# A change to a kernel

A Trainium2 kernel in raw Bass. Each change is traced through the code before it is run; then its result is given, and at the end why.

## The inputs

From the reference program:

~~~python
kernel_name = 'mk_gps_d2_gnn_r8_3cc87e'
~~~

The reference program's inputs, by name, type and shape:

~~~text
x: float32 [6250, 256]
src: int32 [100000]
dst: int32 [100000]
L0_gnn_W: float32 [4, 64, 256]
L0_gnn_att: float32 [4, 128]
L0_mix_Wqkv: float32 [768, 256]
L0_mix_ln1_g: float32 [256]
L0_mix_ln1_b: float32 [256]
L0_mix_W1: float32 [256, 256]
L0_mix_b1: float32 [256]
L0_mix_W2: float32 [256, 256]
L0_mix_b2: float32 [256]
L0_mix_ln2_g: float32 [256]
L0_mix_ln2_b: float32 [256]
L0_ffn_gate_w: float32 [256, 8]
L0_ffn_gate_b: float32 [8]
L0_ffn_w1: float32 [8, 256, 1024]
L0_ffn_b1: float32 [8, 1024]
L0_ffn_w2: float32 [8, 1024, 256]
L0_ffn_b2: float32 [8, 256]
L1_gnn_W: float32 [256, 256]
L1_gnn_att_src: float32 [1, 4, 64]
L1_gnn_att_dst: float32 [1, 4, 64]
L1_gnn_bias: float32 [256]
L1_mix_W_qk: float32 [2, 256, 256]
L1_mix_b_qk: float32 [2, 256]
L1_mix_W_v: float32 [256, 256]
L1_mix_b_v: float32 [256]
L1_mix_gamma: float32 [256]
L1_mix_beta: float32 [256]
L1_ffn_Wr: float32 [256, 8]
L1_ffn_br: float32 [8]
L1_ffn_W1: float32 [8, 256, 512]
L1_ffn_b1: float32 [8, 512]
L1_ffn_W2: float32 [8, 512, 256]
L1_ffn_b2: float32 [8, 256]
L1_ffn_gamma: float32 [256]
L1_ffn_beta: float32 [256]
~~~

## The kernel

This version passes the check below. Parts that the changes do not touch are left out, as marked.

~~~python
import concourse.bass as bass
from concourse import mybir
from contextlib import ExitStack
F32 = mybir.dt.float32
BF16 = mybir.dt.bfloat16
I32 = mybir.dt.int32
ALU = mybir.AluOpType
ACT = mybir.ActivationFunctionType
AX = mybir.AxisListType
N, E, D = 6250, 100000, 256
P, T = 125, 50
J = 125
C = E // J
CP, CK = 100, 8
BC = 40
# ... lines 16 to 19 left out
ZW = D + HEADS
# ... lines 21 to 24 left out
class Count:
    def __init__(self, e, sem):
        self.e, self.sem, self.n = e, sem, 0
    def next(self):
        self.n += 1
        return self.n
    def reset(self):
        if self.n:
            self.e.sem_inc(self.sem, -self.n)
            self.n = 0
# ... lines 35 to 40 left out
class Mem:
# ... lines 42 to 50 left out
    def sb(self, name, shape, dt=F32):
        return self.ctx.enter_context(self.nc.sbuf_tensor(f"{self.stage}_{name}", shape, dt))
    def ps(self, name, shape=(128, 512), dt=F32):
        return self.ctx.enter_context(self.nc.psum_tensor(f"{self.stage}_{name}", list(shape), dt))
    def sem(self, name):
        self.sems.append(self.nc.alloc_semaphore(f"{self.stage}_{name}"))
        return self.sems[-1]
# ... lines 58 to 73 left out
def edge_tables(nc, ed, const, src, dst, start_dram, X, x, zeros):
    ident, tri, iota, rowbase = const.ident, const.tri, const.iota, const.rowbase
    W = CK * J
    with Mem(nc, "et") as m:
# ... lines 78 to 81 left out
        ones = m.sb("ones", [CP, W])
# ... lines 83 to 103 left out
        loaded = m.sem("loaded")
        loaded2 = m.sem("loaded2")
        floaded = m.sem("floaded")
        ch = m.sem("ch")
# ... lines 108 to 119 left out
        stored = m.sem("stored")
# ... lines 121 to 354 left out
def norm_stats(nc, stage, X, mean, rstd, eps, row_stats=None):
# ... lines 356 to 358 left out
        ch, var_ready, sd_ready = m.sem("ch"), m.sem("var_ready"), m.sem("sd_ready")
# ... lines 360 to 396 left out
def gat_weights(nc, stage, w_in, w_out, att, wz):
    with Mem(nc, stage) as m:
        wo = m.sb("wo", [DO, HEADS, D])
        at = m.sb("at", [DO, 2 * HEADS])
        pw = m.ps("pw")
# ... lines 402 to 423 left out
def dense0(nc, const, ed, X, mean, rstd, wz, wkv, wq, zt, edt, edn, edge_ed, qT, kv):
    with Mem(nc, "d0") as m:
        xn = m.sb("xn", [P, 2, D])
        xT = m.sb("xT", [128, 2, 2, P])
# ... lines 428 to 432 left out
        pT = m.ps("pT")
        pz = m.ps("pz")
        pkv = [m.ps("pkv0"), m.ps("pkv1")]
        pq = [m.ps("pq0"), m.ps("pq1")]
        pacc = [m.ps("pacc0"), m.ps("pacc1")]
        ch = m.sem("ch")
        S = {n: [m.sem(n + "0"), m.sem(n + "1")] for n in
             ("xn_ready", "xn_free", "zr_ready", "zr_free", "zr_stored", "exps_ready", "exps_free", "k_ready", "k_free",
              "pkv_ready", "pkv_free", "pq_ready", "pq_free")}
# ... lines 442 to 448 left out
        with nc.Block() as block:
# ... lines 450 to 457 left out
                    e.sem_inc(S["xn_free"][par], 1)
# ... lines 459 to 462 left out
                    e.sem_inc(S["xn_free"][par], -1)
# ... lines 464 to 495 left out
                    e.sem_inc(S["xn_free"][par], 1)
# ... lines 497 to 503 left out
                    e.sem_inc(S["zr_free"][par], -1)
# ... lines 505 to 508 left out
                    e.sem_inc(S["pkv_ready"][par], -1)
# ... lines 510 to 517 left out
                    e.sem_inc(S["pq_ready"][par], -1)
# ... lines 519 to 522 left out
                    e.sem_inc(S["zr_free"][par], 1)
# ... lines 524 to 537 left out
                    e.sem_inc(S["zr_ready"][par], -1)
                    e.dma_start(zt_v[:, bass.ds(t * ZW, ZW)], zr[:, par, 0:ZW]).then_inc(S["zr_stored"][par], 16)
                    e.wait_ge(S["zr_stored"][par], 16)
                    e.sem_inc(S["zr_stored"][par], -16)
                    e.sem_inc(S["zr_free"][par], 1)
# ... lines 543 to 549 left out
            def _(e):
                t_ = nc.tensor
                e.sem_inc(pz_free, 1)
                for par in range(2):
                    e.sem_inc(S["pkv_free"][par], 1)
                    e.sem_inc(S["pq_free"][par], 1)
                def transposes(par):
                    e.wait_ge(S["xn_ready"][par], 1)
                    e.sem_inc(S["xn_ready"][par], -1)
# ... lines 559 to 578 left out
                    e.sem_inc(S["pkv_free"][par], -1)
# ... lines 580 to 583 left out
                    e.sem_inc(S["pq_free"][par], -1)
# ... lines 585 to 610 left out
def chunk_edge_inputs(nc, stage, ed, edt, edge_ed):
    with Mem(nc, stage) as m:
        fe = m.sb("fe", [CP, CK, HEADS])
        gathered, stored = m.counter("gathered"), m.sem("stored")
# ... lines 615 to 626 left out
def gat_edges(nc, stage, const, ed, zt, edge_ed, sums, slope):
    HW = J + 1
    W4 = HEADS * HW
    with Mem(nc, stage) as m:
# ... lines 631 to 644 left out
        NPO = 5
        po = [m.ps(f"po{i}") for i in range(NPO)]
        ch = m.sem("ch")
        S = {n: [m.sem(n + "0"), m.sem(n + "1")] for n in
             ("slot_free", "staged", "edv_ld", "edv_ready", "edv_free", "grp_ready", "oh_free", "out_ready", "out_free", "stored")}
# ... lines 650 to 694 left out
                            e.sem_inc(S["stored"][q % 2], -16)
# ... lines 696 to 823 left out
def gat_extras(nc, m, block, const, ed, sums, extras, extras_stored):
    R = m.sb("R", [CP, CK * GW])
# ... lines 826 to 835 left out
    pb = m.ps("pb")
    po = [m.ps(f"po{k}") for k in range(4)]
    ga = m.counter("ga")
    ch, m_ready, mt_ready, mg_ready, back = (m.sem(x) for x in ("ch", "m_ready", "mt_ready", "mg_ready", "back"))
# ... lines 840 to 949 left out
def gat_merge(nc, stage, const, ed, X, sums, extras, row_stats, zt=None, edn=None, slope=None):
# ... lines 951 to 953 left out
    with Mem(nc, stage) as m, Mem(nc, stage + "x") as mx_:
# ... lines 955 to 960 left out
        ch, df_ready, fac_ready, self_weighed, extras_stored = (m.sem(x) for x in ("ch", "df_ready", "fac_ready", "self_weighed", "extras_stored"))
        share_ready = m.sem("share_ready")
        S = {n: [m.sem(f"{n}{b}") for b in range(SL)] for n in ("ready", "self_ld", "self_free")}
# ... lines 964 to 972 left out
        with nc.Block() as block:
# ... lines 974 to 1028 left out
            def _(e):
                v = nc.vector
                c = Count(e, ch)
                def body(i, b, last):
# ... lines 1033 to 1038 left out
                    if zt is not None:
                        e.wait_ge(S["self_ld"][b], 16)
                        e.sem_inc(S["self_ld"][b], -16)
                        v.tensor_tensor(out=p3[2][:, :, ZW:GW], in0=p3[2][:, :, D:ZW], in1=gh(edn[:, bass.ds(s * (G * HEADS), G * HEADS)]), op=ALU.add).then_inc(ch, 1)
# ... lines 1043 to 1096 left out
def mix0(nc, const, X, mean, rstd, qT, kv, a):
    Q = 2
    NS = T // Q
    with Mem(nc, "m0") as m:
# ... lines 1101 to 1105 left out
        qs = m.sb("qs", [128, 2, Q * 2 * P])
# ... lines 1107 to 1113 left out
        xT = m.sb("xT", [128, 2, Q * P])
# ... lines 1115 to 1120 left out
        pT = m.ps("pT")
        ph = m.ps("ph")
        py = m.ps("py")
# ... lines 1124 to 1126 left out
        S = {n: [m.sem(n + "0"), m.sem(n + "1")] for n in ("qs_ready", "qs_free", "xn_ready", "xn_free", "var_ready", "rstd_ready")}
# ... lines 1128 to 1139 left out
        with nc.Block() as block:
            @block.gpsimd
            def _(e):
# ... lines 1143 to 1146 left out
                c.reset()
                for par in range(2):
                    e.sem_inc(S["qs_free"][par], 1)
                def queries(n, par):
                    e.wait_ge(S["qs_free"][par], 1)
                    e.sem_inc(S["qs_free"][par], -1)
                    g.tensor_copy(qs[:, par, :], qT[:, bass.ds(n * (Q * 2 * P), Q * 2 * P)]).then_inc(S["qs_ready"][par], 1)
                def deviation(n):
                    e.wait_ge(S["var_ready"][n], 1)
                    e.sem_inc(S["var_ready"][n], -1)
                    g.tensor_scalar(ms[:, n, :, 1], ms[:, n, :, 1], 1e-5, None, ALU.add).then_inc(s["pool_ch"], 1)
                    e.wait_ge(s["pool_ch"], 1)
                    e.sem_inc(s["pool_ch"], -1)
                    g.tensor_tensor(out=ms[:, n, :, 2], in0=ms[:, n, :, 1], in1=half[:, :], op=ALU.pow).then_inc(S["rstd_ready"][n], 1)
# ... lines 1161 to 1175 stand in the diff
                turn(0, 0, finish=False)
                with e.Fori(0, (NS - 3) // 2) as i:
                    turn(i * 2 + 1, 1)
                    turn(i * 2 + 2, 0)
                turn(NS - 2, 1, ahead=False)
                turn(NS - 1, 0, ahead=False, attend=False)
                turn(NS, 1, ahead=False, attend=False, middle=False)
            @block.tensor
            def _(e):
                t_ = nc.tensor
                e.sem_inc(s["pt_free"], 1)
                e.sem_inc(s["py_free"], 1)
                def attention(par):
# ... lines 1189 to 1192 left out
                    for q in range(Q):
                        for b in range(2):
                            ins = t_.matmul(pt[:P, q, b * 132:(b + 1) * 132], qs[:, par, (q * 2 + b) * P:(q * 2 + b + 1) * P], kv[:, b * 132:(b + 1) * 132], start=True, stop=True)
# ... lines 1196 to 1230 left out
            def _(e):
                A = nc.scalar
                c = Count(e, s["act_ch"])
                for par in range(2):
                    e.sem_inc(S["xn_free"][par], 1)
                def normed(n, par):
                    e.wait_ge(S["xn_free"][par], 1)
                    e.sem_inc(S["xn_free"][par], -1)
# ... lines 1239 to 1244 left out
                    ins.then_inc(S["xn_ready"][par], 1)
                    c.reset()
                def turn(n, par, ahead=True):
# ... lines 1248 to 1251 left out
                    A.activation(xT[:, :, :], pT[:, 0:2 * Q * P].rearrange("p (b n) -> p b n", b=2), ACT.Copy).then_inc(s["xT_ready"], 1)
# ... lines 1253 to 1268 left out
            def _(e):
                v = nc.vector
                c = Count(e, s["ch"])
                v.tensor_scalar(nmean[:, :], mean[:, :], -1.0, None, ALU.mult).then_inc(s["nm_ready"], 1)
# ... lines 1273 to 1287 left out
                def attend(par):
# ... lines 1289 to 1292 left out
                    v.tensor_scalar(den[:, :, :].rearrange("p q (b g) -> p q b g", b=2), p4[:, :, :, 128:132], 1e-6, None, ALU.add).then_inc(s["ch"], 1)
# ... lines 1294 to 1302 left out
                    e.wait_ge(S["xn_ready"][par], 1)
                    e.sem_inc(S["xn_ready"][par], -1)
                    v.tensor_tensor(out=u[:, :, :], in0=xn[:, par, :, :], in1=at[:, :, :], op=ALU.add).then_inc(s["ch"], 1)
                    e.wait_ge(s["ch"], c.next())
                    e.sem_inc(S["xn_free"][par], 1)
# ... lines 1308 to 1324 left out
                        v.tensor_tensor(out=u2[:, :, :], in0=py[:P, 0:Q * D].rearrange("p (q w) -> p q w", w=D), in1=x1b[:, 1 - par, :, :], op=ALU.add).then_inc(s["ch"], 1)
# ... lines 1326 to 1355 left out
def moe_gate(nc, const, X, mean, rstd, XN, gw, gb, bufx, slot_idx, back_idx, wgt):
    with Mem(nc, "mg") as m:
        xs = m.sb("xs", [P, 2, 2 * D])
        xT = m.sb("xT", [128, 2, 4 * P])
# ... lines 1360 to 1367 left out
        pT = [m.ps("pT0"), m.ps("pT1")]
# ... lines 1369 to 1373 left out
        S = {n: [m.sem(n + "0"), m.sem(n + "1")] for n in ("xn_ready", "pT_ready", "xT_ready", "pl_ready", "pl_free", "xs_free")}
        with nc.Block() as block:
            @block.vector
            def _(e):
# ... lines 1378 to 1381 left out
                def norm(n, par):
# ... lines 1383 to 1387 left out
                    ins.then_inc(S["xn_ready"][par], 1)
# ... lines 1389 to 1411 left out
                v.tensor_reduce(out=tk[:, 0, :], in_=te(lg), axis=AX.X, op=ALU.max).then_inc(s["ch"], 1)
                e.wait_ge(s["ch"], c.next())
                v.tensor_tensor(out=te(lg), in0=te(lg), in1=bc(tk[:, 0, :]), op=ALU.subtract).then_inc(s["ch"], 1)
# ... lines 1415 to 1418 left out
                v.tensor_reduce(out=tk[:, 0, :], in_=te(pr), axis=AX.X, op=ALU.add).then_inc(s["ch"], 1)
# ... lines 1420 to 1422 left out
                v.tensor_tensor(out=te(pr), in0=te(pr), in1=bc(tk[:, 0, :]), op=ALU.mult).then_inc(s["ch"], 1)
                e.wait_ge(s["ch"], c.next())
                v.tensor_reduce(out=tk[:, 0, :], in_=te(pr), axis=AX.X, op=ALU.max).then_inc(s["ch"], 1)
                e.wait_ge(s["ch"], c.next())
                v.tensor_tensor(out=te(oh), in0=te(pr), in1=bc(tk[:, 0, :]), op=ALU.is_equal).then_inc(s["ch"], 1)
                e.wait_ge(s["ch"], c.next())
                v.tensor_scalar(oh[:, :], oh[:, :], -float(NE), float(NE), ALU.mult, ALU.add).then_inc(s["ch"], 1)
                e.wait_ge(s["ch"], c.next())
                ib = const.iota[:P, 0:NE].unsqueeze(1).to_broadcast([P, T, NE])
                v.tensor_tensor(out=te(oh), in0=te(oh), in1=ib, op=ALU.add).then_inc(s["ch"], 1)
                e.wait_ge(s["ch"], c.next())
                v.tensor_reduce(out=tk[:, 1, :], in_=te(oh), axis=AX.X, op=ALU.min).then_inc(s["ch"], 1)
                e.wait_ge(s["ch"], c.next())
                v.tensor_tensor(out=et(ohT), in0=ib, in1=bc(tk[:, 1, :]), op=ALU.is_equal).then_inc(s["ch"], 1)
                e.wait_ge(s["ch"], c.next())
                v.tensor_tensor_scan(out=cum[:, :], data0=rm[:, :], data1=ohT[:, :], initial=0.0, op0=ALU.mult, op1=ALU.add).then_inc(s["ch"], 1)
                e.wait_ge(s["ch"], c.next())
                v.tensor_copy(tot[:, :], cum[:, :].rearrange("p (e t) -> p e t", e=NE)[:, :, T - 1]).then_inc(s["ch"], 1)
# ... lines 1441 to 1445 left out
                v.tensor_tensor(out=c3, in0=c3, in1=poff[:P, 0:NE].unsqueeze(2).to_broadcast([P, NE, T]), op=ALU.add).then_inc(s["ch"], 1)
                e.wait_ge(s["ch"], c.next())
                v.tensor_tensor(out=cum[:, :], in0=cum[:, :], in1=ohT[:, :], op=ALU.mult).then_inc(s["ch"], 1)
                e.wait_ge(s["ch"], c.next())
                v.tensor_reduce(out=tk[:, 2, :], in_=et(cum), axis=AX.X, op=ALU.add).then_inc(s["ch"], 1)
                e.wait_ge(s["ch"], c.next())
                v.tensor_scalar(tk[:, 3, :], tk[:, 2, :], float(CAP0), None, ALU.is_le).then_inc(s["ch"], 1)
                e.wait_ge(s["ch"], c.next())
                v.tensor_tensor(out=wgt[:, :], in0=tk[:, 0, :], in1=tk[:, 3, :], op=ALU.mult).then_inc(s["ch"], 1)
                e.wait_ge(s["ch"], c.next())
                v.tensor_scalar(tk[:, 4, :], tk[:, 2, :], float(CAP0), -1.0, ALU.min, ALU.add).then_inc(s["ch"], 1)
                e.wait_ge(s["ch"], c.next())
                v.scalar_tensor_tensor(tk[:, 4, :], tk[:, 1, :], float(ER), tk[:, 4, :], ALU.mult, ALU.add).then_inc(s["ch"], 1)
                e.wait_ge(s["ch"], c.next())
                v.tensor_copy(back_idx[:, :], tk[:, 4, :]).then_inc(s["ch"], 1)
                e.wait_ge(s["ch"], c.next())
                v.tensor_scalar(tk[:, 5, :], tk[:, 3, :], -OOB, OOB, ALU.mult, ALU.add).then_inc(s["ch"], 1)
                e.wait_ge(s["ch"], c.next())
                v.tensor_tensor(out=tk[:, 5, :], in0=tk[:, 5, :], in1=tk[:, 4, :], op=ALU.add).then_inc(s["ch"], 1)
                e.wait_ge(s["ch"], c.next())
                v.tensor_copy(slot_idx[:, :], tk[:, 5, :]).then_inc(s["ch"], 1)
# ... lines 1467 to 1485 left out
            def _(e):
                t_ = nc.tensor
# ... lines 1488 to 1491 left out
                    e.sem_inc(S["xn_ready"][par], -1)
# ... lines 1493 to 1523 left out
def moe_experts(nc, const, bufx, bufy, w1, w2, b1, b2):
    NF = F0 // 128
    R = 4 * P
    with Mem(nc, "me") as m:
# ... lines 1528 to 1532 left out
        xT = m.sb("xT", [128, 2, R])
        hT = m.sb("hT", [128, NF, R])
        yr = m.sb("yr", [P, 2, 4 * D])
        pT = [m.ps("pT0"), m.ps("pT1")]
        ph = [m.ps(f"ph{i}") for i in range(3)]
        py = [m.ps(f"py{i}") for i in range(2)]
# ... lines 1539 to 1551 left out
        with nc.Block() as block:
# ... lines 1553 to 1622 left out
            def _(e):
                a = nc.scalar
                def transposed(h):
                    for b in range(2):
# ... lines 1627 to 1630 left out
                        a.activation(xT[:, b, :], pT[b][:, 0:R], ACT.Copy).then_inc(xT_ready, 1)
                def half(x, h, last=False):
                    for f in range(NF):
                        e.wait_ge(ph_ready[f % 3], 1)
                        e.sem_inc(ph_ready[f % 3], -1)
                        a.activation(hT[:, f, :], ph[f % 3][:, 0:R], ACT.Relu, bias=b1s[:, bass.ds(x * NF + f, 1)]).then_inc(ph_free[f % 3], 1)
# ... lines 1637 to 1645 left out
            def _(e):
# ... lines 1647 to 1649 left out
                def body(x, p):
                    for h in range(2):
# ... lines 1652 to 1660 left out
                        e.drain().then_inc(S["y_ready"][h], 1)
# ... lines 1662 to 1672 left out
def moe_return(nc, X, bufy, back_idx, wgt):
    G = 5
    with Mem(nc, "mr") as m:
# ... lines 1676 to 1684 left out
        with nc.Block() as block:
# ... lines 1686 to 1695 left out
            def _(e):
# ... lines 1697 to 1700 left out
                def body(i, b, last):
# ... lines 1702 to 1722 left out
                    c.reset()
                c.reset()
                stage(0, 0)
                with e.Fori(0, n_steps // 2 - 1) as i:
                    body(i, 0, False)
                    body(i, 1, False)
# ... lines 1729 to 1744 stand in the diff
        zt_v = zt.rearrange("(p t) w -> p (t w)", t=T)
        with nc.Block() as block:
            @block.vector
            def _(e):
                v = nc.vector
                c = Count(e, ch)
                v.memset(VS[:, :].rearrange("p (t w) -> p t w", w=VW)[:, :, D:VW], 1.0).then_inc(ch, 1)
                e.wait_ge(ch, c.next())
                v.memset(kmax[:, :], -FLT_MAX).then_inc(ch, 1)
                e.wait_ge(ch, c.next())
                for par in range(2):
                    e.sem_inc(S["xn_free"][par], 1)
                c.reset()
                def norm(t, par):
                    e.wait_ge(S["xn_free"][par], 1)
                    e.sem_inc(S["xn_free"][par], -1)
                    v.tensor_scalar(xn[:, par, :], X[:, bass.ds(t * D, D)], mean[:, bass.ds(t, 1)], rstd[:, bass.ds(t, 1)],
                                    ALU.subtract, ALU.mult).then_inc(S["xn_ready"][par], 1)
                def keep(t, par):
                    e.wait_ge(S["pkv_ready"][par], 1)
                    e.sem_inc(S["pkv_ready"][par], -1)
                    k = KS[:, bass.ds(t * D, D)]
                    v.tensor_tensor(out=k, in0=pkv[par][:P, 0:D], in1=bkv[:, 0:D], op=ALU.add).then_inc(ch, 1)
                    e.wait_ge(ch, c.next())
                    v.tensor_tensor(out=VS[:, bass.ds(t * VW, D)], in0=pkv[par][:P, D:2 * D], in1=bkv[:, D:2 * D], op=ALU.add).then_inc(S["pkv_free"][par], 1)
                    v.tensor_tensor(out=kmax[:, :], in0=kmax[:, :], in1=k, op=ALU.max).then_inc(ch, 1)
                    e.wait_ge(ch, c.next())
                    c.reset()
# ... lines 1773 to 1781 left out
            def _(e):
                a = nc.scalar
                def transposed(par):
# ... lines 1785 to 1790 stand in the diff
                        transposed(1 - par)
                    e.wait_ge(pz_ready, 1)
                    e.sem_inc(pz_ready, -1)
                    e.wait_ge(S["zr_free"][par], 1)
                    e.sem_inc(S["zr_free"][par], -1)
# ... lines 1796 to 1811 stand in the diff
                    body(i * 2 + 1, 1)
                body(T - 2, 0)
                body(T - 1, 1, last=True)
                e.drain().then_inc(ed_done, 1)
            @block.gpsimd
            def _(e):
# ... lines 1818 to 1846 stand in the diff
                e.wait_ge(edst, 16)
                e.sem_inc(edst, -16)
            @block.tensor
            def _(e):
                t_ = nc.tensor
# ... lines 1852 to 1858 stand in the diff
                    for b in range(2):
                        ins = t_.transpose(pT[:, b * P:(b + 1) * P], xn[:, par, b * 128:(b + 1) * 128], const.ident[:P, :P])
                    ins.then_inc(pT_ready, 1)
                def body(par, last=False):
# ... lines 1863 to 1867 left out
                    e.sem_inc(pz_free, -1)
                    for b in range(2):
                        ins = t_.matmul(pz[:P, 0:ZW + HEADS], xT[:, par, b * P:(b + 1) * P], wz[:, b, :], start=b == 0, stop=b == 1)
# ... lines 1871 to 1886 stand in the diff
                    body(1)
                body(0)
                body(1, last=True)
def attend1(nc, const, KS, VS, kmax, gbeta, bn):
    with Mem(nc, "a1") as m:
# ... lines 1892 to 1900 left out
        pm = m.ps("pm")
        pb = m.ps("pb")
        pl = [m.ps("pl0"), m.ps("pl1")]
        ch, mt_ready, dg_ready, mb_ready, lam_ready, var_ready, sd_ready = (m.sem(x) for x in ("ch", "mt_ready", "dg_ready", "mb_ready", "lam_ready", "var_ready", "sd_ready"))
        S = {n: [m.sem(n + "0"), m.sem(n + "1")] for n in ("kd_ready", "kd_free", "ke_ready", "ke_free")}
        with nc.Block() as block:
# ... lines 1907 to 1932 left out
            def _(e):
                e.sem_inc(S["ke_free"][0], 1)
                e.sem_inc(S["ke_free"][1], 1)
                def body(t, par):
# ... lines 1937 to 1941 left out
                    e.drain().then_inc(S["kd_free"][par], 1)
# ... lines 1943 to 1947 left out
            def _(e):
# ... lines 1949 to 1960 left out
                v.tensor_copy(mb[:, :], pb[:P, 0:D]).then_inc(ch, 1)
# ... lines 1962 to 1986 left out
                for b in range(2):
                    v.reciprocal(rs[:, b, 2:3], rs[:, b, 1:2]).then_inc(ch, 1)
                    e.wait_ge(ch, c.next())
                    v.tensor_scalar(lam[:, b, :], lam[:, b, :], ag[:, b, 0:1], rs[:, b, 2:3], ALU.subtract, ALU.mult).then_inc(ch, 1)
                    e.wait_ge(ch, c.next())
# ... lines 1992 to 2002 stand in the diff
            @block.sync
            def _(e):
                e.dma_start(bs[:, :], bias.partition_broadcast(P)).then_inc(bias_ld, 16)
                for b in range(2):
                    e.sem_inc(S["q_free"][b], 1)
                def body(n, par):
# ... lines 2009 to 2018 stand in the diff
                    e.wait_ge(S["q_ld"][par], 32)
                    e.sem_inc(S["q_ld"][par], -32)
                    e.wait_ge(S["po_free"][par], 1)
# ... lines 2022 to 2036 stand in the diff
                    v.tensor_tensor(out=x3, in0=x3, in1=bs[:, :].unsqueeze(1).to_broadcast([P, 2, D]), op=ALU.add).then_inc(ch, 1)
                    e.wait_ge(ch, c.next())
                    e.wait_ge(S["po_ready"][par], 1)
                    e.sem_inc(S["po_ready"][par], -1)
                    e.sem_inc(S["q_free"][par], 1)
                    v.tensor_tensor(out=xt, in0=xt, in1=po[par][:P, 0:2 * D], op=ALU.add).then_inc(S["po_free"][par], 1)
                    c.reset()
                steps(e, T // 2, body)
def route1(nc, const, X, mean, rstd, XN, a, w1, w2, b1, b2):
    NF = F1 // 128
    with Mem(nc, "r1") as m:
# ... lines 2048 to 2054 left out
        wb = m.sb("wb", [128, 2])
# ... lines 2056 to 2061 left out
        with nc.Block() as block:
# ... lines 2063 to 2075 left out
            def _(e):
                t = nc.tensor
                e.wait_ge(s["xn_ready"], 1)
                e.sem_inc(s["xn_ready"], -1)
# ... lines 2080 to 2083 left out
                t.matmul(pmn[0:1, 0:D], const.ones[:P, 0:1], XN[:, (T - 1) * D:T * D], start=False, stop=True).then_inc(s["sum_ready"], 1)
# ... lines 2085 to 2096 left out
                t.matmul(pt[:, 2:4], const.ones[0:1, 0:128], sc[0:1, 8:10], start=True, stop=True).then_inc(s["wb_ready"], 1)
# ... lines 2098 to 2110 left out
            def _(e):
# ... lines 2112 to 2119 left out
                e.sem_inc(s["xn_ready"], 1)
# ... lines 2121 to 2199 left out
                e.wait_ge(s["wb_ready"], 1)
                e.sem_inc(s["wb_ready"], -1)
                v.tensor_copy(wb[:, :], pt[:, 2:4]).then_inc(s["ch"], 1)
# ... lines 2203 to 2205 left out
                for n in range(2):
                    v.tensor_scalar(w2[:, n, :, :], w2[:, n, :, :], wb[:, n:n + 1], None, ALU.mult).then_inc(s["ch"], 1)
                    e.wait_ge(s["ch"], c.next())
                    v.tensor_scalar(b2s[:, n, :], b2s[:, n, :], wb[:P, n:n + 1], None, ALU.mult).then_inc(s["ch"], 1)
# ... lines 2210 to 2213 left out
def ffn1(nc, const, X, XN, w1, w2, b1, b2, a, out):
    NF = F1 // 128
    with Mem(nc, "x1") as m:
        gb = m.sb("gb", [P, 2, D])
        xs = m.sb("xs", [P, 4 * D])
        xT = m.sb("xT", [128, 2, 4 * P])
# ... lines 2220 to 2225 left out
        pT = [m.ps("pT0"), m.ps("pT1")]
# ... lines 2227 to 2244 left out
        with nc.Block() as block:
            @block.gpsimd
            def _(e):
# ... lines 2248 to 2255 left out
                def deviation():
                    e.wait_ge(s["norm_ready"], 1)
                    e.sem_inc(s["norm_ready"], -1)
                    g.tensor_scalar(ms[:, :, 1], ms[:, :, 1], 1e-5, None, ALU.add).then_inc(s["g"], 1)
                    e.wait_ge(s["g"], 1)
                    e.sem_inc(s["g"], -1)
                    g.tensor_tensor(out=ms[:, :, 2], in0=ms[:, :, 1], in1=half[:, :], op=ALU.pow).then_inc(s["norm_done"], 1)
# ... lines 2263 to 2270 left out
            def _(e):
                t_ = nc.tensor
# ... lines 2273 to 2312 left out
            def _(e):
                A = nc.scalar
                def transposed(n):
                    for b in range(2):
                        e.wait_ge(S["pT_ready"][b], 1)
                        e.sem_inc(S["pT_ready"][b], -1)
                        A.activation(xT[:, b, 0:n * P], pT[b][:, 0:n * P], ACT.Copy).then_inc(s["xT_ready"], 1)
                def body(n, after):
                    for f in range(2 * NF):
                        e.wait_ge(ph_ready[f % 3], 1)
                        e.sem_inc(ph_ready[f % 3], -1)
                        A.activation(hT[:, f, 0:n * P], ph[f % 3][:, 0:n * P], ACT.Gelu, bias=b1[:, f // NF, f % NF:f % NF + 1]).then_inc(ph_free[f % 3], 1)
# ... lines 2325 to 2383 left out
class Const:
    def __init__(self, m):
# ... lines 2386 to 2389 left out
        self.ones = self.all[:, 384:512]
        self.rowbase = self.all[:, 512:512 + CK]
def const_table():
# ... lines 2393 to 2395 left out
    out[:, 128:256] = np.triu(np.ones((128, 128)), 1)
# ... lines 2397 to 2401 left out
def network(nc, a, out):
    dram = lambda n, shape, dt=F32: nc.dram_tensor(n, list(shape), dt).ap()
    start_dram = dram("start_dram", [C, J])
    zt = dram("zt", [N, ZW])
    edt = dram("edt", [N, HEADS])
    edge_ed = dram("edge_ed", [E + BC * J, HEADS])
    sums = dram("sums", [NB * P * BC, GW])
# ... lines 2409 to 2415 stand in the diff
        X = m.sb("X", [P, T * D])
        mean = m.sb("mean", [P, T])
        rstd = m.sb("rstd", [P, T])
        loaded = m.sem("loaded")
        with nc.Block() as block:
            @block.sync
            def _(e):
                e.dma_start(const.all[:, :], a["consts"][:, :]).then_inc(loaded, 16)
                e.wait_ge(loaded, 16)
                e.sem_inc(loaded, -16)
        zeros = [bufx.rearrange("(p r w) d -> p r (w d)", p=125, r=16), edge_ed.rearrange("(p r w) h -> p r (w h)", p=120, r=5)]
        edge_tables(nc, ed, const, a["src"], a["dst"], start_dram, X, a["x"], zeros)
        norm_stats(nc, "n0", X, mean, rstd, 1e-5)
        with Mem(nc, "l0") as l:
            edn = l.sb("edn", [P, T * HEADS])
            kv = l.sb("kv", [128, 2 * 132])
            with Mem(nc, "q") as mq:
                qT = mq.sb("qT", [128, T * 2 * P])
                wz = mq.sb("wz", [128, 2, ZW + HEADS])
                wkv = mq.sb("wkv", [128, 2, 2 * D])
                wq = mq.sb("wq", [128, 2, D])
                with nc.Block() as block:
                    @block.sync
                    def _(e):
                        w = a["mix_wqkv"].rearrange("(b i) o -> i b o", b=2)
                        e.dma_start(wq[:, :, :], w[:, :, 0:D]).then_inc(loaded, 16)
                        e.dma_start(wkv[:, :, :], w[:, :, D:3 * D]).then_inc(loaded, 16)
                        e.wait_ge(loaded, 32)
                        e.sem_inc(loaded, -32)
# ... lines 2445 to 2453 left out
        with Mem(nc, "f0") as l:
            back_idx = l.sb("back_idx", [P, T], I32)
            wgt = l.sb("wgt", [P, T])
            with Mem(nc, "f0g") as g:
# ... lines 2458 to 2461 left out
                with nc.Block() as block:
                    @block.sync
                    def _(e):
                        e.dma_start(gw[:, :, :], a["L0_ffn_gate_w"].rearrange("(b i) x -> i b x", b=2)).then_inc(loaded, 16)
                        e.dma_start(gb[:, :], a["L0_ffn_gate_b"].partition_broadcast(P)).then_inc(loaded, 16)
                        e.wait_ge(loaded, 32)
                        e.sem_inc(loaded, -32)
                moe_gate(nc, const, X, mean, rstd, XN, gw, gb, bufx, slot_idx, back_idx, wgt)
# ... lines 2470 to 2472 left out
        norm_stats(nc, "n2", X, mean, rstd, 1e-5)
        with Mem(nc, "l1") as l:
            edn = l.sb("edn", [P, T * HEADS])
            with Mem(nc, "l1m") as g:
# ... lines 2477 to 2483 stand in the diff
                gbeta = g.sb("gbeta", [128, 4])
                kmax = g.sb("kmax", [P, D])
                bn = g.sb("bn", [128, 2, D])
# ... lines 2487 to 2495 stand in the diff
                        e.dma_start(bq[:, :], a["mix1_bq"]).then_inc(loaded, 16)
                        e.dma_start(gbeta[:, :], a["mix1_gbeta"]).then_inc(loaded, 16)
# ... lines 2498 to 2506 stand in the diff
                row_stats = r.sb("row_stats", [P, T * 6])
                gat_merge(nc, "gm1", const, ed, X, sums, extras, row_stats, zt=zt, edn=edn, slope=0.2)
                norm_stats(nc, "n3", X, mean, rstd, 1e-5, row_stats)
        with Mem(nc, "f1") as l:
# ... lines 2511 to 2515 left out
            route1(nc, const, X, mean, rstd, XN, a, w1, w2, b1, b2)
            ffn1(nc, const, X, XN, w1, w2, b1, b2, a, out)
def kernel(**inputs):
    import numpy as _np
# ... lines 2520 to 2522 left out
    data = {k: _np.asarray(v) for k, v in inputs.items()}
    data["consts"] = const_table()
    data["mix_wqkv"] = _np.transpose(data.pop("L0_mix_Wqkv"))
    data["mix_w1"] = _np.transpose(data.pop("L0_mix_W1"))
    data["mix_w2"] = _np.transpose(data.pop("L0_mix_W2"))
    data["mix_b1"] = _np.transpose(data.pop("L0_mix_b1").reshape(2, 128))
# ... lines 2529 to 2534 stand in the diff
    att = [data.pop(n).reshape(HEADS, DO) for n in ("L1_gnn_att_src", "L1_gnn_att_dst")]
    data["gnn1_att"] = _np.transpose(_np.concatenate(att, 0))
    w = data.pop("L0_gnn_W")
    data["gnn0_w_in"] = _np.transpose(w, (2, 0, 1)).reshape(D, D)
    data["gnn0_w_out"] = _np.transpose(w, (1, 0, 2))
    att = data.pop("L0_gnn_att").reshape(HEADS, 2, DO)
    data["gnn0_att"] = _np.transpose(att, (2, 1, 0)).reshape(DO, 2 * HEADS)
    arrays, args = {}, {}
    for name, x in data.items():
        x = _np.ascontiguousarray(x)
# ... lines 2545 to 2550 left out
~~~

## The check

Each version is built for the chip and then run in the instruction-level simulator with its race detector on. The run must end, and the outputs must be finite and agree with the reference within bounds. A version can fail by a data race, a semaphore race, a deadlock, NaN or inf, wrong values, a read of memory that it has not written, or a refusal by the build. The simulator fills memory that was never written with NaN and refuses most reads of bytes that still belong to an earlier tile. The race detector takes semaphore waits and drains, with what follows from them, as order. Queue order serves between TensorE's matmuls and transposes, except in the row-tile case below; on another engine it does not order a compute instruction's write after an earlier compute instruction's read, whatever the distance. It also counts as data races, when nothing orders them, two engines on one PSUM bank and 32-partition quadrant, reads included; two matmuls from different row tiles of one tiling mode into one bank and quadrant; and two Pool instructions in which different Q7 cores both read or both write the same 16 partitions, the cores being counted from each operand's start partition. A wait on an engine's compute instruction covers its earlier compute instructions. Most reads of SBUF or PSUM bytes last written under another tensor's name are refused, padding included.

## Change 1, to the kernel above

~~~diff
--- before.py
+++ after.py
@@ -1161,15 +1161,15 @@
                 def turn(n, par, attend=True, finish=True, ahead=True, middle=True):
                     if ahead:
                         queries(n + 2, par)
+                    if attend:
+                        deviation(0)
+                    if finish:
+                        deviation(1)
                     if middle:
                         e.wait_ge(s["x1_for_sum"], 1)
                         e.sem_inc(s["x1_for_sum"], -1)
                         g.tensor_tensor(out=x1b[:, par, :, :], in0=x1[:, par, :, :], in1=both(2), op=ALU.add).then_inc(s["x1b_ready"], 1)
                         g.tensor_tensor(out=xpair(n), in0=xpair(n), in1=both(4), op=ALU.add).then_inc(s["xb_ready"], 1)
-                    if attend:
-                        deviation(0)
-                    if finish:
-                        deviation(1)
                 queries(0, 0)
                 queries(1, 1)
                 deviation(0)
@@ -1729,16 +1729,16 @@
                 body(n_steps // 2 - 1, 0, False)
                 body(n_steps // 2 - 1, 1, True)
 VW = D + 1
-def dense1(nc, const, ed, X, mean, rstd, wz, wqk, wv, bkv, bq, zt, edt, edn, edge_ed, KS, VS, kmax, q_dram):
+def dense1(nc, const, ed, X, mean, rstd, wz, wk, wv, bkv, zt, edt, edn, edge_ed, KS, VS, kmax, xT_dram):
     with Mem(nc, "d1") as m:
         xn = m.sb("xn", [P, 2, D])
         xT = m.sb("xT", [128, 2, 2 * P])
         zr = m.sb("zr", [P, 2, ZW + HEADS])
-        qs = m.sb("qs", [128, 2, 2 * P])
+        xo = m.sb("xo", [128, 2, 2 * P])
         pT = m.ps("pT")
-        pz, pkv, pq = m.ps("pz"), [m.ps("pkv0"), m.ps("pkv1")], [m.ps("pq0"), m.ps("pq1")]
+        pz, pkv = m.ps("pz"), [m.ps("pkv0"), m.ps("pkv1")]
         S = {n: [m.sem(n + "0"), m.sem(n + "1")] for n in
-             ("xn_ready", "xn_free", "zr_ready", "zr_free", "zr_stored", "pkv_ready", "pkv_free", "pq_ready", "pq_free", "q_ready", "q_stored", "q_free")}
+             ("xn_ready", "xn_free", "zr_ready", "zr_free", "zr_stored", "pkv_ready", "pkv_free", "xo_ready", "xo_stored", "xo_free")}
         pT_ready, xT_ready, ch, pz_ready, pz_free, ed_done, edst, row_ready = (
             m.sem(x) for x in ("pT_ready", "xT_ready", "ch", "pz_ready", "pz_free", "ed_done", "edst", "row_ready"))
         scattered = m.counter("scattered")
@@ -1785,6 +1785,9 @@
                     e.wait_ge(pT_ready, 1)
                     e.sem_inc(pT_ready, -1)
                     e.sem_inc(S["xn_free"][par], 1)
+                    e.wait_ge(S["xo_free"][par], 1)
+                    e.sem_inc(S["xo_free"][par], -1)
+                    a.activation(xo[:, par, :], pT[:, 0:2 * P], ACT.Copy).then_inc(S["xo_ready"][par], 1)
                     a.activation(xT[:, par, :], pT[:, 0:2 * P], ACT.Copy).then_inc(xT_ready, 1)
                 def body(t, par, last=False):
                     if not last:
@@ -1796,16 +1799,9 @@
                     a.activation(zr[:, par, :], pz[:P, 0:ZW + HEADS], ACT.Copy).then_inc(S["zr_ready"][par], 1)
                     a.activation(edn[:, bass.ds(t * HEADS, HEADS)], pz[:P, ZW:ZW + HEADS], ACT.Copy).then_inc(pz_free, 1)
                     e.drain().then_inc(row_ready, 1)
-                    e.wait_ge(S["pq_ready"][par], 1)
-                    e.sem_inc(S["pq_ready"][par], -1)
-                    e.wait_ge(S["q_free"][par], 1)
-                    e.sem_inc(S["q_free"][par], -1)
-                    a.activation(qs[:, par, 0:P], pq[par][:, 0:P], ACT.Identity, bias=bq[:, 0:1])
-                    a.activation(qs[:, par, P:2 * P], pq[par][:, P:2 * P], ACT.Identity, bias=bq[:, 1:2]).then_inc(S["pq_free"][par], 1)
-                    e.drain().then_inc(S["q_ready"][par], 1)
                 for par in range(2):
                     e.sem_inc(S["zr_free"][par], 1)
-                    e.sem_inc(S["q_free"][par], 1)
+                    e.sem_inc(S["xo_free"][par], 1)
                 transposed(0)
                 with e.Fori(0, T // 2 - 1) as i:
                     body(i * 2, 0)
@@ -1818,29 +1814,38 @@
                 scatter_edge_inputs(e, ed, edn, edge_ed, row_ready, scattered)
             @block.sync
             def _(e):
-                def store(t, par):
+                def input_out(t, par):
+                    e.wait_ge(S["xo_ready"][par], 1)
+                    e.sem_inc(S["xo_ready"][par], -1)
+                    e.dma_start(xT_dram[bass.ds(t * 128, 128), :], xo[:, par, :]).then_inc(S["xo_stored"][par], 16)
+                def input_stored(par):
+                    e.wait_ge(S["xo_stored"][par], 16)
+                    e.sem_inc(S["xo_stored"][par], -16)
+                    e.sem_inc(S["xo_free"][par], 1)
+                def rows_out(t, par):
                     e.wait_ge(S["zr_ready"][par], 1)
                     e.sem_inc(S["zr_ready"][par], -1)
                     e.dma_start(zt_v[:, bass.ds(t * ZW, ZW)], zr[:, par, 0:ZW]).then_inc(S["zr_stored"][par], 16)
-                    e.wait_ge(S["q_ready"][par], 1)
-                    e.sem_inc(S["q_ready"][par], -1)
-                    e.dma_start(q_dram[bass.ds(t * 128, 128), :], qs[:, par, :]).then_inc(S["q_stored"][par], 16)
-                def stored(par):
+                def rows_stored(par):
                     e.wait_ge(S["zr_stored"][par], 16)
                     e.sem_inc(S["zr_stored"][par], -16)
                     e.sem_inc(S["zr_free"][par], 1)
-                    e.wait_ge(S["q_stored"][par], 16)
-                    e.sem_inc(S["q_stored"][par], -16)
-                    e.sem_inc(S["q_free"][par], 1)
-                store(0, 0)
-                store(1, 1)
-                stored(0)
+                def step(t, par):
+                    input_out(t + 1, 1 - par)
+                    input_stored(par)
+                    rows_out(t, par)
+                    rows_stored(1 - par)
+                input_out(0, 0)
+                input_out(1, 1)
+                input_stored(0)
+                rows_out(0, 0)
                 with e.Fori(0, T // 2 - 1) as i:
-                    store(i * 2 + 2, 0)
-                    stored(1)
-                    store(i * 2 + 3, 1)
-                    stored(0)
-                stored(1)
+                    step(i * 2 + 1, 1)
+                    step(i * 2 + 2, 0)
+                input_stored(1)
+                rows_out(T - 1, 1)
+                rows_stored(0)
+                rows_stored(1)
                 e.wait_ge(ed_done, 1)
                 e.sem_inc(ed_done, -1)
                 e.dma_start(edt.rearrange("(p t) w -> p (t w)", t=T), edn[:, :]).then_inc(edst, 16)
@@ -1852,7 +1857,6 @@
                 e.sem_inc(pz_free, 1)
                 for par in range(2):
                     e.sem_inc(S["pkv_free"][par], 1)
-                    e.sem_inc(S["pq_free"][par], 1)
                 def transposes(par):
                     e.wait_ge(S["xn_ready"][par], 1)
                     e.sem_inc(S["xn_ready"][par], -1)
@@ -1871,16 +1875,10 @@
                     ins.then_inc(pz_ready, 1)
                     e.wait_ge(S["pkv_free"][par], 1)
                     e.sem_inc(S["pkv_free"][par], -1)
-                    for n, w in enumerate((wqk[:, :, D:2 * D], wv[:, :, :])):
+                    for n, w in enumerate((wk, wv)):
                         for b in range(2):
                             ins = t_.matmul(pkv[par][:P, n * D:(n + 1) * D], xT[:, par, b * P:(b + 1) * P], w[:, b, :], start=b == 0, stop=b == 1)
                     ins.then_inc(S["pkv_ready"][par], 1)
-                    e.wait_ge(S["pq_free"][par], 1)
-                    e.sem_inc(S["pq_free"][par], -1)
-                    for o in range(2):
-                        for b in range(2):
-                            ins = t_.matmul(pq[par][:, o * P:(o + 1) * P], wqk[:, b, o * 128:(o + 1) * 128], xT[:, par, b * P:(b + 1) * P], start=b == 0, stop=b == 1)
-                    ins.then_inc(S["pq_ready"][par], 1)
                 transposes(0)
                 with e.Fori(0, T // 2 - 1) as i:
                     body(0)
@@ -1992,11 +1990,15 @@
                     v.tensor_scalar(bn[:, b, :], lam[:, b, :], gbeta[:, b:b + 1], gbeta[:, 2 + b:3 + b], ALU.mult, ALU.add).then_inc(ch, 1)
                     e.wait_ge(ch, c.next())
                 c.reset()
-def query1(nc, X, bn, q_dram, bias):
+def query1(nc, const, X, bn, wq_t, bq, xT_dram, bias):
     with Mem(nc, "q1") as m:
         qs = m.sb("qs", [128, 2, 4 * P])
         bs = m.sb("bs", [P, D])
-        ch, bias_ld = m.sem("ch"), m.sem("bias_ld")
+        bqb = m.sb("bqb", [128, 2, P])
+        wb = m.sb("wb", [128, 2, D])
+        pw = m.ps("pw")
+        pb = m.ps("pb")
+        ch, bias_ld, bqb_ready, pw_ready, wb_ready = (m.sem(x) for x in ("ch", "bias_ld", "bqb_ready", "pw_ready", "wb_ready"))
         po = [m.ps("po0"), m.ps("po1")]
         S = {n: [m.sem(n + "0"), m.sem(n + "1")] for n in ("q_ld", "q_free", "po_ready", "po_free")}
         with nc.Block() as block:
@@ -2009,10 +2011,20 @@
                     e.wait_ge(S["q_free"][par], 1)
                     e.sem_inc(S["q_free"][par], -1)
                     for t in range(2):
-                        e.dma_start(qs[:, par, t * 2 * P:(t + 1) * 2 * P], q_dram[bass.ds(n * 256 + t * 128, 128), :]).then_inc(S["q_ld"][par], 16)
+                        e.dma_start(qs[:, par, t * 2 * P:(t + 1) * 2 * P], xT_dram[bass.ds(n * 256 + t * 128, 128), :]).then_inc(S["q_ld"][par], 16)
                 steps(e, T // 2, body)
             @block.tensor
             def _(e):
+                e.wait_ge(bqb_ready, 1)
+                e.sem_inc(bqb_ready, -1)
+                for b in range(2):
+                    nc.tensor.matmul(pb[:P, 0:D], bqb[:, b, :], bn[:, b, :], start=b == 0, stop=b == 1)
+                for o in range(2):
+                    for b in range(2):
+                        ins = nc.tensor.matmul(pw[:, o * D:(o + 1) * D], wq_t[:, b, o * 128:(o + 1) * 128], bn[:, b, :], start=b == 0, stop=b == 1)
+                ins.then_inc(pw_ready, 1)
+                e.wait_ge(wb_ready, 1)
+                e.sem_inc(wb_ready, -1)
                 for b in range(2):
                     e.sem_inc(S["po_free"][b], 1)
                 def body(n, par):
@@ -2022,15 +2034,25 @@
                     e.sem_inc(S["po_free"][par], -1)
                     for t in range(2):
                         for b in range(2):
-                            ins = nc.tensor.matmul(po[par][:P, t * D:(t + 1) * D], qs[:, par, (t * 2 + b) * P:(t * 2 + b + 1) * P], bn[:, b, :], start=b == 0, stop=b == 1)
+                            ins = nc.tensor.matmul(po[par][:P, t * D:(t + 1) * D], qs[:, par, (t * 2 + b) * P:(t * 2 + b + 1) * P], wb[:, b, :], start=b == 0, stop=b == 1)
                     ins.then_inc(S["po_ready"][par], 1)
                 steps(e, T // 2, body)
             @block.vector
             def _(e):
                 v = nc.vector
                 c = Count(e, ch)
+                for b in range(2):
+                    v.tensor_scalar(bqb[:, b, :], const.ones[:, 0:P], bq[:, b:b + 1], None, ALU.mult).then_inc(ch, 1)
+                    e.wait_ge(ch, c.next())
+                e.sem_inc(bqb_ready, 1)
                 e.wait_ge(bias_ld, 16)
                 e.sem_inc(bias_ld, -16)
+                e.wait_ge(pw_ready, 1)
+                e.sem_inc(pw_ready, -1)
+                v.tensor_copy(wb[:, :, :], pw[:, 0:2 * D].rearrange("p (o w) -> p o w", w=D)).then_inc(wb_ready, 1)
+                v.tensor_tensor(out=bs[:, :], in0=bs[:, :], in1=pb[:P, 0:D], op=ALU.add).then_inc(ch, 1)
+                e.wait_ge(ch, c.next())
+                c.reset()
                 def body(n, par):
                     xt = X[:, bass.ds(n * (2 * D), 2 * D)]
                     x3 = xt.rearrange("p (q w) -> p q w", w=D)
@@ -2409,7 +2431,7 @@
     extras = dram("extras", [C, GW])
     bufx = dram("bufx", [NE * ER, D])
     bufy = dram("bufy", [NE * ER, D])
-    q_dram = dram("q_dram", [T * 128, 2 * P])
+    xT_dram = dram("xT_dram", [T * 128, 2 * P])
     with Mem(nc, "g") as m:
         const = Const(m)
         ed = Edges(m)
@@ -2477,7 +2499,8 @@
                 VS = g.sb("VS", [P, T * VW])
                 KS = g.sb("KS", [P, T * D])
                 wz = g.sb("wz", [128, 2, ZW + HEADS])
-                wqk = g.sb("wqk", [128, 2, 2 * D])
+                wq_t = g.sb("wq_t", [128, 2, D])
+                wk = g.sb("wk", [128, 2, D])
                 wv = g.sb("wv", [128, 2, D])
                 bkv = g.sb("bkv", [P, 2 * D])
                 bq = g.sb("bq", [128, 2])
@@ -2487,9 +2510,8 @@
                 with nc.Block() as block:
                     @block.sync
                     def _(e):
-                        w = a["L1_mix_W_qk"]
-                        for n in range(2):
-                            e.dma_start(wqk[:, :, n * D:(n + 1) * D], w[n, :, :].rearrange("(b i) o -> i b o", b=2)).then_inc(loaded, 16)
+                        e.dma_start(wq_t[:, :, :], a["mix1_wq_t"].rearrange("(b i) o -> i b o", b=2)).then_inc(loaded, 16)
+                        e.dma_start(wk[:, :, :], a["L1_mix_W_qk"][1, :, :].rearrange("(b i) o -> i b o", b=2)).then_inc(loaded, 16)
                         e.dma_start(wv[:, :, :], a["L1_mix_W_v"].rearrange("(b i) o -> i b o", b=2)).then_inc(loaded, 16)
                         e.dma_start(bkv[:, 0:D], a["L1_mix_b_qk"][1, :].partition_broadcast(P)).then_inc(loaded, 16)
                         e.dma_start(bkv[:, D:2 * D], a["L1_mix_b_v"].partition_broadcast(P)).then_inc(loaded, 16)
@@ -2498,9 +2520,9 @@
                         e.wait_ge(loaded, 112)
                         e.sem_inc(loaded, -112)
                 gat_weights(nc, "gw1", a["L1_gnn_W"], a["gnn1_w_out"], a["gnn1_att"], wz)
-                dense1(nc, const, ed, X, mean, rstd, wz, wqk, wv, bkv, bq, zt, edt, edn, edge_ed, KS, VS, kmax, q_dram)
+                dense1(nc, const, ed, X, mean, rstd, wz, wk, wv, bkv, zt, edt, edn, edge_ed, KS, VS, kmax, xT_dram)
                 attend1(nc, const, KS, VS, kmax, gbeta, bn)
-                query1(nc, X, bn, q_dram, a["L1_gnn_bias"])
+                query1(nc, const, X, bn, wq_t, bq, xT_dram, a["L1_gnn_bias"])
             chunk_edge_inputs(nc, "gi1", ed, edt, edge_ed)
             gat_edges(nc, "ge1", const, ed, zt, edge_ed, sums, 0.2)
             with Mem(nc, "rs1") as r:
@@ -2529,6 +2551,7 @@
     data["ffn0_b1"] = _np.transpose(data.pop("L0_ffn_b1").reshape(NE * F0 // 128, 128))
     data["ffn1_b1"] = _np.transpose(data.pop("L1_ffn_b1").reshape(NE, F1 // 128, 128), (0, 2, 1)).reshape(NE * 128, F1 // 128)
     data["ffn1_b2"] = data.pop("L1_ffn_b2")
+    data["mix1_wq_t"] = _np.transpose(data["L1_mix_W_qk"][0])
     data["mix1_bq"] = _np.transpose(data["L1_mix_b_qk"][0].reshape(2, 128))
     data["mix1_gbeta"] = _np.concatenate([_np.transpose(data.pop(n).reshape(2, 128)) for n in ("L1_mix_gamma", "L1_mix_beta")], 1)
     data["gnn1_w_out"] = _np.transpose(data["L1_gnn_W"].reshape(D, HEADS, DO), (2, 1, 0))
~~~

### Trace

1. The hunks in order:
   - mix0 Pool `turn`: `deviation(0)` and `deviation(1)` move ahead of the `middle` block (`var_ready`, `rstd_ready`, `x1_for_sum`, `x1b_ready`, `xb_ready`).
   - dense1 header: `qs` becomes `xo`, the `pq` banks go, and `xo_ready/xo_stored/xo_free` replace the pq and q semaphores.
   - dense1 ScalarE: an extra copy of `pT` into `xo`; the q block goes.
   - dense1 sync: new `input_out`, `input_stored`, `rows_out`, `rows_stored` and `step`.
   - dense1 TensorE: `pq` matmuls removed; `wk, wv` used.
   - query1: `bqb`, `wb`, banks `pw` and `pb`, three new semaphores; queries come from `xT_dram`.
   - network and host data: `xT_dram`, `wq_t`, `wk`, `mix1_wq_t`, argument lists.

2. mix0: can Pool now wait for a variance that needs this turn's sum?
   - The flags give the pipeline. `turn(0, 0, finish=False)` has nothing to finish, `turn(NS - 1, ..., attend=False)` has no next step, and `turn(NS, ..., middle=False)` only finishes. So turn n attends n+1, sums n and finishes n-1.
   - The finish reads `x1b[:, 1 - par, :, :]`. For turn n that is the slot written in turn n-1, whose `middle` Pool has already executed. In turn 1, slot 0 was filled by turn 0.
   - `deviation(0)` serves the attend, whose printed lines read `xn` and `at`, not `x1b`.
   - So neither variance shows data need of turn n's `middle`. NS = 25: turns 1 to 22 in the loop, then 23, 24 and 25, unchanged.
   - The VectorE turn's own waits are left out, so an `x1b_ready` or `xb_ready` wait placed before the second variance cannot be excluded from the printed lines.

3. mix0: does the move open a race? `deviation` writes `ms`; the sums write `x1b` and `xpair(n)`. These are disjoint. `x1_for_sum` still precedes the sum. The write of `x1b[par]` comes later than before, so an old read of that slot in turn n-1 has more cover. No new overlap appears.

4. dense1 ScalarE: who holds `pT` while two copies read it? `xo` is copied first and carries `xo_ready`; `xT` is copied second and carries `xT_ready`. A wait on the second covers the first, since ScalarE is strict FIFO by the Trainium skill's PSUM page and the check grants earlier instructions. The TensorE wait on `xT_ready` that guards the next transposes lies in lines left out, but its meaning is unchanged. Both readers are on one engine, so there is no two-engine bank meeting between them.

5. The removed `pq_ready` wait also held ScalarE until TensorE had finished with `xT[par]`. Does anything still order a rewrite of `xT`?
   - Take t=2, slot 0. The write in `transposed(0)` follows `e.wait_ge(pT_ready, 1)` for the t=2 transpose.
   - Transposes for t=0 and t=1 come from the initial call and body 0, so those for t=2 come in TensorE's body 1, after body 0's `pz` and `pkv` matmuls in program order.
   - The Trainium skill's TensorE page says MATMULs start and complete in program order, so `pT_ready` for t=2 covers the slot-0 reads of body 0. The same holds at t=49 with slot 1.
   - `pT_ready` cannot run ahead: each transpose needs the earlier `xT_ready`. `pz_free` still paces `pz`, `zr_free` still paces `zr`. The rewrite is ordered.

6. `xo` handshake:
   - `xo_free` starts at 1 for both slots, set by ScalarE before `transposed(0)`. Each copy takes it to 0.
   - Sync waits `xo_ready[par]`, lowers it, stores, waits `xo_stored` at 16, lowers it by 16 and raises `xo_free`. One DMA per slot is in flight per semaphore, so partial counts from another DMA cannot fill it.
   - The old drain served two activations; now one activation writes the whole slot and carries the increment.

7. Sync order by hand:
   - Prologue: inputs 0 and 1 out, input 0 stored, rows 0 out. ScalarE body 0 runs `transposed(1)` first, with `xo_free[1]` at 1, so input 1 arrives before rows 0.
   - `step(1,1)`: input 2 from slot 0, already freed; input 1 stored; rows 1; rows 0 stored. ScalarE body 1 makes input 2, then row 1: the same order.
   - `step(2,0)`: input 3, input 2 stored, rows 2 (slot freed by rows 0), rows 1 stored.
   - The loop makes 24 trips, t=1 to 48. `step(48,0)` sends input 49 and rows 48 and retires rows 47. The tail retires input 49, sends rows 49, and retires rows 48 and 49.
   - There are 50 inputs and 50 rows, matching ScalarE's `transposed(0)` plus 49 calls. No wait faces the wrong way.

8. Layout: `xo[:, par, :]` is 128 by 250, block b at column b*125, and `xT_dram` is 6400 by 250. query1 loads t at column t*250 and reads `(t * 2 + b) * P`. The order matches, and all bytes are stored before the block ends.

9. query1 arithmetic: `wq_t` holds the transpose of Wq, so its block b slice with `bn[:, b, :]` sums over output features: `pw` = Wq·bn, input block o at columns o*256. `wb[:, o, :]` takes it, then x·`wb` contracts input blocks. `pb` = bq·bn, repeated over 125 rows by `bqb`, and goes into `bs`. This equals (x·Wq + bq)·bn. Shapes: K=128, N=256, `pw` 512 columns, one bank.

10. PSUM groups: both `pw` groups share the bank, but the second starts after the first has stopped. The Trainium skill's PSUM page says `first_mm` clears bits, not data, so the first half survives. `pb` is a separate bank. Four banks are used.

11. query1 order:
    - VectorE waits `ch` at 1 and 2, then raises `bqb_ready`. TensorE runs `pb`, then `pw`; `pw_ready` covers both. VectorE copies `wb`, and TensorE waits `wb_ready` before the body.
    - The addition to `bs` follows `bias_ld` at 16, reads one PSUM operand in `pb`, and waits `ch` at 3 before the reset by 3. TensorE writes only `po` meanwhile.
    - The body now uses `bs` with the bias included once. Waits close on both sides.

12. Loads: `wq_t`, `wk`, `wv`, two halves of `bkv`, `bq`, `gbeta` make seven DMAs, 112, the awaited value. `wq_t` plus `wk` take what `wqk` took. query1 grows by 1000 + 2048 bytes to about 8 KiB, near dense1's own buffers in the same space. `bq`, `bn` and `const.ones` are written before use. `L1_mix_W_qk` is read without being popped, so the `wk` load keeps its source.

13. The riskiest new access is the `xT` rewrite without the `pq_ready` wait, closed by `e.wait_ge(pT_ready, 1)` in TensorE order. The remaining doubt is the unprinted VectorE turn in mix0, where a wait placed badly would hang. Printed lines point to none, so a pass is expected.

Verdict before the run: it passes the check (chance of passing: 83 in 100).

### Result

The version passed the check.

## Why change 1 passed

A near version deadlocked:

~~~text
DeadlockException: Deadlock detected!
simulate(): machine quiescent with 5 timeline(s) still parked — deadlock:
  Core 0: SP waits for ACT, ACT waits for SP.
  The program has branches, so an instruction said to be still to come may never run.
  Core 0: SP is stuck at I-7834 (EventSemaphore, just before kernel.py:1823): d1_zr_ready1 (Sem110) is 0 and must be >= 1. ACT I-7534 (Activation, kernel.py:1799) would add 1, but comes 5 instructions after I-7527, where ACT is stuck; 1 more instruction would add to it.
[cut]
~~~

From that version to this one:

~~~diff
--- before.py
+++ after.py
@@ -1815,27 +1815,36 @@
             @block.sync
             def _(e):
-                def store(t, par):
+                def input_out(t, par):
                     e.wait_ge(S["xo_ready"][par], 1)
                     e.sem_inc(S["xo_ready"][par], -1)
                     e.dma_start(xT_dram[bass.ds(t * 128, 128), :], xo[:, par, :]).then_inc(S["xo_stored"][par], 16)
+                def input_stored(par):
+                    e.wait_ge(S["xo_stored"][par], 16)
+                    e.sem_inc(S["xo_stored"][par], -16)
+                    e.sem_inc(S["xo_free"][par], 1)
+                def rows_out(t, par):
                     e.wait_ge(S["zr_ready"][par], 1)
                     e.sem_inc(S["zr_ready"][par], -1)
                     e.dma_start(zt_v[:, bass.ds(t * ZW, ZW)], zr[:, par, 0:ZW]).then_inc(S["zr_stored"][par], 16)
-                def stored(par):
+                def rows_stored(par):
                     e.wait_ge(S["zr_stored"][par], 16)
                     e.sem_inc(S["zr_stored"][par], -16)
                     e.sem_inc(S["zr_free"][par], 1)
-                    e.wait_ge(S["xo_stored"][par], 16)
-                    e.sem_inc(S["xo_stored"][par], -16)
-                    e.sem_inc(S["xo_free"][par], 1)
-                store(0, 0)
-                store(1, 1)
-                stored(0)
+                def step(t, par):
+                    input_out(t + 1, 1 - par)
+                    input_stored(par)
+                    rows_out(t, par)
+                    rows_stored(1 - par)
+                input_out(0, 0)
+                input_out(1, 1)
+                input_stored(0)
+                rows_out(0, 0)
                 with e.Fori(0, T // 2 - 1) as i:
-                    store(i * 2 + 2, 0)
-                    stored(1)
-                    store(i * 2 + 3, 1)
-                    stored(0)
-                stored(1)
+                    step(i * 2 + 1, 1)
+                    step(i * 2 + 2, 0)
+                input_stored(1)
+                rows_out(T - 1, 1)
+                rows_stored(0)
+                rows_stored(1)
                 e.wait_ge(ed_done, 1)
                 e.sem_inc(ed_done, -1)
~~~

The easiest place to break is the handshake of two slots between ScalarE and sync. In `body(t, par)` ScalarE first calls `transposed(1 - par)` for the next tile, which waits on `xo_free`, and only later raises `zr_ready[par]`. Sync must therefore free an `xo` slot without first waiting for a row that ScalarE makes after taking that slot again.

The near version did not. Its `store(1, 1)` waits for `zr_ready` of tile 1, and `stored(0)`, which raises `xo_free[0]`, comes after it. ScalarE's body 1 wants `xo` slot 0 for tile 2 before it writes row 1. The message shows SP at `d1_zr_ready1`, which is 0, and ACT stuck at I-7527, ahead of I-7534, which would add 1. ACT's own wait is cut; it is likely `xo_free[0]`.

Here `input_stored(0)` precedes `rows_out(0, 0)`, and in `step` `input_stored(par)` precedes `rows_out(t, par)`. Freeing input t's slot waits for its own DMA and, in queue order, for input t+1 and row t-1, all of which ScalarE makes before it wants that slot again. Step t-1 frees the slot that body t fills, and its `rows_stored(1 - par)` retires row t-2, whose `zr` slot row t needs. The deciding rule, a circular wait in program order, comes from the code and the message.

On a chip. No chip run of this version is shown, and a pass in the simulator leaves that open.

The trace in hindsight. The forecast was right. Step 7 decided it: it ran the new sync order, had "input 2 from slot 0, already freed" before rows 1, and counted 50 inputs and 50 rows, which recount correctly. It did not say why retiring the input before `rows_out` matters, and step 13 named the `xT` rewrite as riskiest instead.



Step 2 left open the VectorE turn in mix0; the simulator pass settles that no hang or race arises there. Step 5 rested, without saying so, on left-out lines of the TensorE `body`: where it calls `transposes` and where it waits for `xT_ready`. Step 4 named its left-out wait. The pass agrees with both.

To carry over. When a change makes a producer fill a second double-buffered output ahead of the first, check that the consumer's queue frees the early buffer before it waits for any item that the producer makes after reusing it.
